# A change to a kernel

A Trainium2 kernel in raw Bass for eight cores. Each change is traced through the code before it is run; then its result is given, and at the end why.

## The inputs

From the reference program:

~~~python
kernel_name = 'mk_prb_d1_jaxref_2048_1445ce'
def setup_inputs(seed: int = 0):
    np.random.seed(seed)
    _w = jnp.asarray
    def _L0_attn_setup():
        import jax, jax.numpy as jnp
        import numpy as np
        EPS = 1e-15
        HEAD_DIM = 32
        PAD_VAL = 1.0
        key = jax.random.key(seed)
        k1, k2, k3, k4 = jax.random.split(key, 4)
        B, N, C = (2, 4096, 2048)
        s = 1.0 / np.sqrt(C).astype(np.float32)
        x = jax.random.normal(k1, (B, N, C), jnp.float32)
        w_qkv = jax.random.normal(k2, (3 * C, C), jnp.float32) * s
        w_proj = jax.random.normal(k3, (C, C), jnp.float32) * s
        b_proj = jax.random.normal(k4, (C,), jnp.float32) * 0.01
        return {'x': x, 'w_qkv': w_qkv, 'w_proj': w_proj, 'b_proj': b_proj}
    _L0_attn_in = _L0_attn_setup()
    def _L0_ffn_setup():
        import jax, jax.numpy as jnp
        import numpy as np
        DIM = 2048
        HIDDEN = 8192
        GROUP = 64
        def _ternary_weight(w, group_size):
            wb = w.astype(jnp.bfloat16)
            wg = wb.reshape(-1, group_size)
            scale = jnp.clip(jnp.mean(jnp.abs(wg), axis=-1, keepdims=True), 1e-08, None)
            q = jnp.clip(jnp.round(wg / scale), -1.0, 1.0)
            qs = (q * scale).reshape(w.shape).astype(w.dtype)
            return w + jax.lax.stop_gradient(qs - w)
        def _rms_norm(x):
            eps = jnp.asarray(jnp.finfo(x.dtype).eps, x.dtype)
            ms = jnp.mean(jnp.square(x), axis=-1, keepdims=True)
            return x * jax.lax.rsqrt(ms + eps)
        key = jax.random.key(seed)
        k_x, k_fc, k_proj = jax.random.split(key, 3)
        x = jax.random.normal(k_x, (4, 4096, DIM), dtype=jnp.float32)
        W_fc = jax.random.normal(k_fc, (HIDDEN, DIM), dtype=jnp.float32) / np.sqrt(DIM)
        W_proj = jax.random.normal(k_proj, (DIM, HIDDEN), dtype=jnp.float32) / np.sqrt(HIDDEN)
        return {'x': x, 'W_fc': W_fc, 'W_proj': W_proj}
    _L0_ffn_in = _L0_ffn_setup()
    _d = {
        "L0_attn_x": _L0_attn_in["x"],
        "L0_attn_w_qkv": _L0_attn_in["w_qkv"],
        "L0_attn_w_proj": _L0_attn_in["w_proj"],
        "L0_attn_b_proj": _L0_attn_in["b_proj"],
        "L0_ffn_W_fc": _L0_ffn_in["W_fc"],
        "L0_ffn_W_proj": _L0_ffn_in["W_proj"],
    }
    _x0 = _d["L0_attn_x"]
    _d["L0_attn_x"] = jax.random.normal(jax.random.fold_in(jax.random.key(seed), 1), (4, 2048, 2048), dtype=_x0.dtype)
    del _x0
    return _d
~~~

## The kernel

This version passes the check below. Parts that the changes do not touch are left out, as marked.

~~~python
import numpy as np
import concourse.bass as bass
import concourse.mybir as mybir
from concourse.bass_utils import run_bass_kernel_spmd
F32 = mybir.dt.float32
BF16 = mybir.dt.bfloat16
ALU = mybir.AluOpType
ACT = mybir.ActivationFunctionType
AXX = mybir.AxisListType.X
C = 2048
TOK = 2048
OWN = 1024
HID = 8192
NCH = 8
NUNIT = 16 * NCH
RT = 5
RR = 4
LN_EPS = 1e-5
ATT_EPS = 1e-15
RMS_EPS = float(np.finfo(np.float32).eps)
KV_X = [0, 1, 5, 6, 3, 4, 7]
KV_C = {1: 0, 4: 0, 5: 1, 6: 1}
NPROD = 28
def up_order():
    out = []
    for c in range(NCH):
        if c == 0:
            out += [(0, i, 0) for i in range(4)] + [(0, i, 1) for i in range(4)]
            out += [(0, i, t) for i in range(4, 8) for t in range(2)]
        else:
            out += [(c, i, t) for i in range(8) for t in range(2)]
    return out
UP = up_order()
def kv_tile(tt):
    m, i = divmod(tt, 4)
    n, blk = divmod(m, 2)
    pb, idx = divmod(n, 7)
    return pb, idx, blk, i
NTT = NPROD * 8
CTILES = [tt for tt in range(NTT) if kv_tile(tt)[1] in KV_C]
CIDX = {tt: k for k, tt in enumerate(CTILES)}
def build_program():
    nc = bass.Bass("TRN2", target_bir_lowering=False)
    def din(name, shape, dt=F32):
        return nc.dram_tensor(name, shape, dt, kind="ExternalInput").ap()
    def dint(name, shape, dt):
        return nc.dram_tensor(name, shape, dt, kind="Internal").ap()
    xd = din("xd", [16, 128, C])
    xr = din("xr", [16, 128, OWN])
    w1d = din("w1d", [64, 128, 16 * 128])
# ... lines 51 to 55 left out
    y = nc.dram_tensor("y", [16, 128, OWN], F32, kind="ExternalOutput").ap()
# ... lines 57 to 59 left out
    F0 = K0 + 8192
    def at(name, shape, dt, off):
        return nc.alloc_sbuf_tensor_at(name, [128] + shape, dt, offset=off)
# ... lines 63 to 65 left out
    st = at("st", [2, 24], F32, K0 + 6784)
    mv = at("mv", [2, 2], F32, K0 + 6976)
    sd = at("sd", [2, 1], F32, K0 + 7008)
    rs = at("rs", [2, 1], F32, K0 + 7040)
    nb = at("nb", [2, 1], F32, K0 + 7072)
    ks = at("ks", [16], F32, K0 + 7104)
    xnh = at("xnh", [16, OWN], BF16, F0)
# ... lines 73 to 75 left out
    trn = [at(f"trn{i}", [2048], BF16, F0 + 98304 + 4096 * i) for i in range(RT)]
    raw = [at(f"raw{i}", [2048], BF16, (F0 + 118784 + 4096 * i) if i < 3 else F0 + 200192) for i in range(RR)]
    pos = at("pos", [2048], BF16, F0 + 131072)
    neg = at("neg", [2048], BF16, F0 + 135168)
    s1 = at("s1", [256], F32, F0 + 139264)
    s1t = at("s1t", [256], F32, F0 + 140288)
    sg = at("sg", [32], F32, K0 + 7168)
    sgb = at("sgb", [32], BF16, K0 + 7296)
    sc = at("sc", [256], BF16, F0 + 141312)
    hf = at("hf", [256], BF16, F0 + 141824)
    nh = at("nh", [256], BF16, F0 + 142336)
    rt = [at(f"rt{i}", [512], F32, F0 + 142848 + 2048 * i) for i in range(2)]
    gt = [at(f"gt{i}", [512], F32, F0 + 146944 + 2048 * i) for i in range(2)]
    qt = [at(f"qt{i}", [512], F32, F0 + 151040 + 2048 * i) for i in range(2)]
    stg = [at(f"stg{i}", [512], F32, F0 + 155136 + 2048 * i) for i in range(4)]
    gs = [at(f"gs{i}", [512], F32, F0 + 163328 + 2048 * i) for i in range(2)]
    M0 = F0 + 167424
    xt = [at(f"xt{i}", [C], F32, M0 + 8192 * i) for i in range(2)]
    bnc = at("bnc", [2, 16, 256], BF16, M0 + 16384)
    bgx = [at(f"bgx{i}", [4, 2, 512], BF16, M0 + 8192 * i) for i in range(2)]
    bgf = [at(f"bgf{i}", [512], F32, M0 + 16384 + 2048 * i) for i in range(4)]
    bgo = at("bgo", [4, 2, 512], BF16, M0 + 24576)
    wr = [at(f"wr{i}", [8, 512], F32, F0 + 16384 * i) for i in range(4)]
    xo = [at(f"xo{i}", [8, 2, 512], BF16, F0 + o) for i, o in enumerate((118784, 65536, 81920))]
    wo = [at(f"wo{i}", [2, 8, 512], BF16, M0 + 16384 * i) for i in range(2)]
    u2 = at("u2", [8, 512], F32, F0 + 98304)
    u3 = at("u3", [8, 512], F32, F0 + 142848)
    cc = [at(f"cc{i}", [512], F32, F0 + 114688 + 2048 * i) for i in range(2)]
    kvt = [at(f"kvt{i}", [1056], BF16, F0 + 135168 + 2112 * i) for i in range(3)]
    t2 = at("t2", [2, 512], F32, F0 + 200192)
    bdh = at("bdh", [16, 128], BF16, F0 + 159232)
    bdl = at("bdl", [16, 128], BF16, F0 + 163328)
    wqr = [at(f"wqr{i}", [16, 128], F32, M0 + 16384 * i) for i in range(2)]
    wqo = [at(f"wqo{i}", [2, 16, 128], BF16, M0 + 16384 * i + 8192) for i in range(2)]
    xqh = at("xqh", [16, OWN], BF16, F0)
    xql = at("xql", [16, OWN], BF16, F0 + 32768)
# ... lines 112 to 115 left out
    qh = [at(f"qh{i}", [512], BF16, F0 + 149504 + 1024 * i) for i in range(3)]
    ql = [at(f"ql{i}", [512], BF16, F0 + 152576 + 1024 * i) for i in range(3)]
    rec = at("rec", [512], F32, F0 + 143360)
    att = [at(f"att{i}", [512], F32, F0 + 145408 + 2048 * i) for i in range(2)]
    fa = [at(f"fa{i}", [512], F32, F0 + 2048 * i) for i in range(3)]
    fx = [at(f"fx{i}", [512], F32, F0 + 6144 + 2048 * i) for i in range(3)]
    ft = at("ft", [512], F32, F0 + 12288)
    fo = [at(f"fo{i}", [512], F32, F0 + 14336 + 2048 * i) for i in range(3)]
    pb = [nc.alloc_psum_tensor(f"pb{i}", [128, 512], F32) for i in range(8)]
    def S(name):
        return nc.alloc_semaphore(name)
    s_cst = S("s_cst")
    s_x = [S("s_x0"), S("s_x1")]
    s_mv = S("s_mv")
    s_sd = S("s_sd")
    s_rs = S("s_rs")
    s_nrm = S("s_nrm")
    s_lnt = S("s_lnt")
    s_lnh = S("s_lnh")
    s_lnl = S("s_lnl")
    s_xst = S("s_xst")
    s_pst = S("s_pst")
    s_bgx = [S("s_bgx0"), S("s_bgx1")]
    s_pl = S("s_pl")
    s_bgh = S("s_bgh")
    s_bgl = S("s_bgl")
    s_bgs = S("s_bgs")
    s_raw = [S(f"s_raw{i}") for i in range(RR)]
    s_rf = S("s_rf")
    s_trn = S("s_trn")
# ... lines 146 to 178 left out
    s_nd = S("s_nd")
    s_at = S("s_at")
    s_ah = S("s_ah")
    s_al = S("s_al")
    s_fl = [S(f"s_fl{i}") for i in range(3)]
    s_out = [S(f"s_out{i}") for i in range(3)]
    LNP = {8 + 16 * (i // 4) + 2 * (i % 4): 8 + i for i in range(8)}
    BG = {34 + 5 * b + i: (b, i) for b in range(16) for i in range(5)}
    def is_up(u):
        return u % 16 < 8
    def up_groups(u):
        return [n for n, (c, i, t) in enumerate(UP) if 16 * c + i == u]
    def x_dst(t, q):
        if t < 8:
            return (xnh[:, 4 * q:4 * q + 4, 128 * t:128 * t + 128],
                    xnl[:, 4 * q:4 * q + 4, 128 * t:128 * t + 128])
        b = 128 * (t % 2)
        return (bnc[:, 0, 4 * q:4 * q + 4, b:b + 128],
                bnc[:, 1, 4 * q:4 * q + 4, b:b + 128])
    def b4(p):
        return p[:].rearrange("p (k t) -> p k t", k=4)
    def quarters(u):
        return (16, 128) if is_up(u) else (8, 256)
    with nc.Block() as block:
        @block.sync
        def _(e):
            e.dma_start(out=ct[:].rearrange("p a b -> p (a b)"), in_=cst[:, :]).then_inc(s_cst, 16)
            e.dma_start(out=bp[:], in_=bpd[:, :]).then_inc(s_cst, 16)
            def load_x(t):
                if t >= 2:
                    e.wait_ge(s_lnt, 4 * (t - 1))
                e.dma_start(out=xt[t % 2][:], in_=xd[t, :, :]).then_inc(s_x[t % 2], 16)
            def store_own(half):
                e.wait_ge(s_lnl, 16 * (half + 1))
                for f in range(2):
                    for k, src in enumerate((xnh, xnl)):
                        e.dma_start(out=xop[0, 2 * half + f, :, :, k, :],
                                    in_=src[:, 8 * f:8 * f + 8, 512 * half:512 * half + 512]
                                    ).then_inc(s_xst, 16)
            def store_peer(q):
                e.wait_ge(s_lnl, 4 * (10 + 2 * q))
                half, part = divmod(q, 2)
                for f in range(2):
                    for k in range(2):
                        e.dma_start(out=xop[1, 2 * half + f, :, :, k, 256 * part:256 * part + 256],
                                    in_=bnc[:, k, 8 * f:8 * f + 8, :]).then_inc(s_pst, 16)
# ... lines 225 to 228 left out
            for t in range(8, 16):
                load_x(t)
                if t == 8:
                    store_own(1)
                if t >= 10 and t % 2 == 0:
                    store_peer((t - 10) // 2)
            store_peer(3)
# ... lines 236 to 254 left out
            for m in range(2 * NPROD):
                n, blk = divmod(m, 2)
                if m == 0:
                    e.wait_ge(s_trn, NUNIT)
                elif m == 1:
                    e.wait_ge(s_dn, 32 * NCH)
# ... lines 261 to 275 left out
            def load_f(f):
                o, th = divmod(f, 2)
                if f >= 3:
                    e.wait_ge(s_qe, 32 + f - 2)
                e.dma_start(out=fa[f % 3][:], in_=acc[o, th, :, :]).then_inc(s_fl[f % 3], 16)
                e.dma_start(out=fx[f % 3][:], in_=xr[o, :, 512 * th:512 * th + 512]
                            ).then_inc(s_fl[f % 3], 16)
# ... lines 283 to 291 left out
            for i in range(3):
                e.wait_ge(s_out[i], 16 * len(range(i, 32, 3)))
        @block.gpsimd
        def _(e):
            def load_raw(u):
                if u >= NUNIT:
                    return
                if u >= RR:
                    e.wait_ge(s_rf, u - RR + 1)
                c, i = divmod(u, 16)
                src = w1d[8 * c + i, :, :] if i < 8 else w2d[8 * c + i - 8, :, :]
                e.dma_start(out=raw[u % RR][:], in_=src).then_inc(s_raw[u % RR], 16)
            def add_q(n):
                th = UP[n][2]
                before = [k for k in range(n) if UP[k][2] == th]
                e.wait_ge(s_q, n + 1)
                if before:
                    e.wait_ge(s_qa, before[-1] + 1)
                e.tensor_tensor(gs[th][:], gs[th][:], qt[n % 2][:], ALU.add).then_inc(s_qa, 1)
            def accumulate(k):
                o, th = divmod(k % 32, 2)
                e.wait_ge(s_dne, k + 1)
                if k < 32:
                    e.dma_start(out=acc[o, th, :, :], in_=stg[k % 4][:]).then_inc(s_acc[k % 4], 16)
                else:
                    e.dma_start(out=acc[o, th, :, :], in_=stg[k % 4][:],
                                accum_op=ALU.add).then_inc(s_acc[k % 4], 16)
            def sums(b, i, h):
                src = bgx[b % 2]
                f0, f1, f2, f3 = bgf
                if i < 2:
                    if i == 0 and h == 0:
                        e.wait_ge(s_bgx[b % 2], 16 * (b // 2 + 1))
                        if b:
                            e.wait_ge(s_bgl, b)
                    f, o = ((f0, 0), (f1, 2), (f2, 3), (f3, 1))[2 * i + h]
                    e.tensor_tensor(f[:], src[:, o, 0, :], src[:, o, 1, :], ALU.add).then_inc(s_pl, 1)
                elif i == 2 and h == 0:
                    e.wait_ge(s_pl, 12 * b + 4)
                    e.tensor_tensor(f2[:], f2[:], f1[:], ALU.add).then_inc(s_pl, 1)
                elif i == 2:
                    e.tensor_tensor(f1[:], f0[:], f1[:], ALU.subtract).then_inc(s_pl, 1)
                elif i == 3 and h == 0:
                    e.wait_ge(s_pl, 12 * b + 6)
                    e.tensor_tensor(f0[:], f2[:], f0[:], ALU.subtract).then_inc(s_pl, 1)
                elif i == 3:
                    e.wait_ge(s_pl, 12 * b + 7)
                    e.tensor_tensor(f3[:], f3[:], f0[:], ALU.subtract).then_inc(s_pl, 1)
                else:
                    e.wait_ge(s_bgh, 2 * b + h + 1)
                    for o, f in ((0, f2), (2, f1)) if h == 0 else ((1, f0), (3, f3)):
                        e.tensor_tensor(bgo[:, o, 1, :], f[:], bgo[:, o, 0, :], ALU.subtract).then_inc(s_pl, 1)
                    if h:
                        e.wait_ge(s_pl, 12 * b + 12)
                        e.engine_nop().then_inc(s_bgl, 1)
            def load_w(p, i):
                e.dma_start(out=wr[i][:].rearrange("p k t -> p (k t)"), in_=wkv[p, i, :, :]
                            ).then_inc(s_wr[i], 16)
            for u in range(RR):
                load_raw(u)
            e.memset(gs[0][:], 0.0).then_inc(s_gz, 1)
            e.memset(gs[1][:], 0.0).then_inc(s_gz, 1)
            e.wait_ge(s_gz, 2)
            for u in range(RR, 6):
                load_raw(u)
            for n in range(4):
                add_q(n)
            for u in range(NUNIT):
                load_raw(u + 6)
                if is_up(u):
                    for h, n in enumerate(up_groups(u)):
                        if n >= 4:
                            add_q(n)
                        if u in BG:
                            sums(*BG[u], h)
                else:
                    for k in range(4):
                        accumulate(32 * (u // 16) + 4 * (u % 16 - 8) + k)
                        if u in BG and k < 2:
                            sums(*BG[u], k)
                if 120 <= u < 124:
                    e.wait_ge(s_up, len(UP))
                    load_w(0, (0, 2, 1, 3)[u - 120])
            for p in range(1, 4):
                for i, last in ((1, 3), (2, 4), (0, 5), (3, 6)):
                    e.wait_ge(s_wop, 4 * (7 * (p - 1) + last + 1))
                    load_w(p, i)
            for o in range(32):
                if o < 2:
                    e.wait_ge(s_kvp, 8 * (NPROD - 1 + o))
                else:
                    e.wait_ge(s_wqs, o - 1)
                e.dma_start(out=wqr[o % 2][:].rearrange("p k t -> p (k t)"), in_=wqd[o, :, :]
                            ).then_inc(s_wqr[o % 2], 16)
        @block.tensor
        def _(e):
            e.wait_ge(s_cst, 32)
            def transposes(t, qs=range(4)):
                e.wait_ge(s_nrm, t + 1)
                for q in qs:
                    if 4 * t + q >= 2:
                        e.wait_ge(s_lnl, 4 * t + q - 1)
                    for k in range(4):
                        r = e.transpose(pb[6 + q % 2][:, 128 * k:128 * k + 128],
                                        xt[t % 2][:, 512 * q + 128 * k:512 * q + 128 * k + 128],
                                        ct[:, 1, :])
                    r.then_inc(s_lnt, 1)
            def up(n):
                c, i, th = UP[n]
                u = 16 * c + i
                e.wait_ge(s_trn, u + 1)
                e.wait_ge(s_lnl, 16 * (th + 1))
                if n >= 3:
                    e.wait_ge(s_upe, n - 2)
                w = trn[u % RT][:].rearrange("p (k t) -> p k t", k=16)
                t = slice(512 * th, 512 * th + 512)
                for k in range(16):
                    e.matmul(pb[n % 3][:], w[:, k, :], xnh[:, k, t], start=(k == 0), stop=False)
                    r = e.matmul(pb[n % 3][:], w[:, k, :], xnl[:, k, t], start=False, stop=(k == 15))
                r.then_inc(s_up, 1)
            def down(k):
# ... lines 413 to 415 left out
                e.wait_ge(s_trn, u + 1)
                if k >= 3:
                    e.wait_ge(s_dne, k - 2)
                w = trn[u % RT][:].rearrange("p (k t) -> p k t", k=8)
                t = slice(512 * th, 512 * th + 512)
                for j in range(8):
                    if r32 < 2:
                        e.wait_ge(s_lo, 16 * c + (2 * j + 1 + th if c else 15 + th))
                    lhs = w[:, j, 128 * (o % 2):128 * (o % 2) + 128]
                    e.matmul(pb[3 + k % 3][:], lhs, hh[:, j, t], start=(j == 0), stop=False)
                    r = e.matmul(pb[3 + k % 3][:], lhs, hl[:, j, t], start=False, stop=(j == 7))
                r.then_inc(s_dn, 1)
            transposes(0)
            transposes(1)
            transposes(2)
            transposes(3)
            up(0)
            transposes(4)
            up(1)
            transposes(5)
            up(2)
            transposes(6)
            up(3)
            transposes(7)
            for i in range(4):
                up(4 + i)
            for u in range(4, NUNIT):
                if is_up(u):
                    for n in up_groups(u):
                        up(n)
                else:
                    for k in range(4):
                        down(32 * (u // 16) + 4 * (u % 16 - 8) + k)
                        if k == 1 and u in LNP:
                            transposes(LNP[u], (0, 1))
                        if k == 1 and u - 1 in LNP:
                            transposes(LNP[u - 1], (2, 3))
                if u == 123:
                    e.wait_ge(s_qa, len(UP))
                    for th in range(2):
                        e.matmul(pb[6 + th][:], ct[:, 0, :], gs[th][:], start=True, stop=True
                                 ).then_inc(s_ms, 1)
            def vk(k):
                p, idx, blk, i = kv_tile(CTILES[k])
                ch = KV_C[idx]
                first = blk == 0 and i == 0 and idx in (1, 5)
                last = blk == 1 and i == 3 and idx in (4, 6)
                e.wait_ge(s_kvl, k + 1)
                if first and p:
                    e.wait_ge(s_vke, 4 * p + 1)
                elif first:
                    e.wait_ge(s_msr, 2)
                t = kvt[k % 3]
# ... lines 469 to 496 left out
            def attend(f):
                g, th = divmod(f, 2)
                if f == 0:
                    e.wait_ge(s_dnm, 1)
                e.wait_ge(s_qe, f + 1)
                if f >= 2:
                    e.wait_ge(s_at, f - 1)
                for ps, ah, al in ((pb[3 + f % 2], bdh, bdl), (pb[5 + f % 2], dnh, dnl)):
                    e.matmul(ps[:], ah[:, g, :], qh[f % 3][:], start=True, stop=False)
                    e.matmul(ps[:], al[:, g, :], qh[f % 3][:], start=False, stop=False)
                    r = e.matmul(ps[:], ah[:, g, :], ql[f % 3][:], start=False, stop=True)
                r.then_inc(s_nd, 1)
            e.wait_ge(s_xq, 16 * 8)
            for f in range(64):
# ... lines 511 to 522 left out
                for k in range(16):
                    if f == 32 and k in (3, 8):
                        attend(30 if k == 3 else 31)
                    if f in (32, 33) and k >= 14:
                        e.wait_ge(s_al, f - 3 + 2 * (k - 14))
                    e.matmul(pb[f % 3][:], w[:, 0, k, :], xh[:, k, t], start=(k == 0), stop=False)
                    e.matmul(pb[f % 3][:], w[:, 1, k, :], xh[:, k, t], start=False, stop=False)
                    r = e.matmul(pb[f % 3][:], w[:, 0, k, :], xl[:, k, t], start=False, stop=(k == 15))
                r.then_inc(s_qp, 1)
                if f == 0:
                    while done < len(CTILES):
                        vk(done)
                        done += 1
                if 2 <= f < 32:
                    attend(f - 2)
        @block.vector
        def _(e):
            def stats(t):
                b = t % 2
                e.wait_ge(s_x[b], 16 * (t // 2 + 1))
                for k in range(4):
                    e.bn_stats(st[:, b, 6 * k:6 * k + 6], xt[b][:, 512 * k:512 * k + 512])
                e.drain()
                e.bn_aggr(mv[:, b, :], st[:, b, :]).then_inc(s_mv, 1)
            def scale(t):
                b = t % 2
                e.wait_ge(s_sd, t + 1)
                e.reciprocal(rs[:, b, :], sd[:, b, :])
                e.drain()
                e.tensor_scalar(nb[:, b, :], mv[:, b, 0:1], -1.0, rs[:, b, :], ALU.mult, ALU.mult
                                ).then_inc(s_rs, 1)
            def low(t, qs=range(4)):
                for q in qs:
                    hi, lo = x_dst(t, q)
                    e.wait_ge(s_lnh, 4 * t + q + 1)
                    e.tensor_tensor(lo, b4(pb[6 + q % 2]), hi, ALU.subtract).then_inc(s_lnl, 1)
            def ternary(u, between=None):
                if u >= NUNIT:
                    if between:
                        between()
                    return
                a, n = quarters(u)
                def v(t):
                    return t[:].rearrange("p (k t) -> p k t", k=a)
                def bc(t):
                    return t[:, 0:n].rearrange("p (o t) -> p o t", o=1).broadcast_to([128, a, n])
                m = 64 // a
                w = v(raw[u % RR])
                if u:
                    e.wait_ge(s_trn, u)
                e.wait_ge(s_raw[u % RR], 16 * (u // RR + 1))
                e.tensor_reduce(s1[:, 0:n], raw[u % RR][:].rearrange("p (k t) -> p t k", k=a),
                                AXX, ALU.add, apply_absolute_value=True)
                e.drain()
                e.transpose(s1t[:, 0:n], s1[:, 0:n])
                e.drain()
                e.tensor_reduce(sg[:], s1t[:, 0:n].rearrange("p (g m) -> p g m", m=m), AXX, ALU.add)
                e.drain()
                e.tensor_scalar(sgb[:], sg[:], 1.0 / 64.0, 1e-8, ALU.mult, ALU.max)
                e.drain()
                e.transpose(sc[:, 0:n].rearrange("p (g m) -> p g m", m=m),
                            sgb[:].rearrange("p (g o) -> p g o", o=1).broadcast_to([128, 32, m]))
                e.drain()
                e.tensor_scalar(hf[:, 0:n], sc[:, 0:n], 0.5, None, ALU.mult)
                e.tensor_scalar(nh[:, 0:n], sc[:, 0:n], -0.5, None, ALU.mult)
                e.drain()
                e.tensor_tensor(v(pos), w, bc(hf), ALU.is_gt)
                e.tensor_tensor(v(neg), w, bc(nh), ALU.is_lt).then_inc(s_rf, 1)
                if between:
                    between()
                e.drain()
                e.tensor_tensor(pos[:], pos[:], neg[:], ALU.subtract)
                e.drain()
                if u >= RT:
                    v0 = u - RT
                    if is_up(v0):
                        e.wait_ge(s_up, max(up_groups(v0)) + 1)
                    else:
                        e.wait_ge(s_dn, 32 * (v0 // 16) + 4 * (v0 % 16 - 8) + 4)
                e.tensor_tensor(v(trn[u % RT]), v(pos), bc(sc), ALU.mult).then_inc(s_trn, 1)
            def square_low(n):
                c, i, th = UP[n]
                t = slice(512 * th, 512 * th + 512)
                e.wait_ge(s_hi, n + 1)
                e.tensor_tensor(hl[:, i, t], gt[n % 2][:], hh[:, i, t], ALU.subtract).then_inc(s_lo, 1)
            def prep_add(n, q):
                p, idx = divmod(n, 7)
# ... lines 610 to 615 left out
                if idx == 2:
                    e.tensor_tensor(a[:, s, :], b[:, s, :], a[:, s, :], ALU.subtract)
                    e.drain()
                    if n or q:
                        e.wait_ge(s_wop, 4 * n + q)
                    e.tensor_tensor(t2[:], c[:, s, :], a[:, s, :], ALU.subtract).then_inc(s_wa, 1)
                elif idx == 3:
                    e.tensor_tensor(b[:, s, :], c[:, s, :], b[:, s, :], ALU.subtract).then_inc(s_wa, 1)
                elif idx == 4:
                    e.tensor_tensor(d[:, s, :], d[:, s, :], c[:, s, :], ALU.subtract)
                    e.drain()
                    e.tensor_tensor(d[:, s, :], d[:, s, :], a[:, s, :], ALU.add).then_inc(s_wa, 1)
                else:
                    e.engine_nop().then_inc(s_wa, 1)
            def w_piece(n, q):
                s = slice(2 * q, 2 * q + 2)
                src = {0: wr[0], 1: wr[2], 3: wr[1], 4: wr[2], 5: wr[0], 6: wr[3]}
                return t2[:] if n % 7 == 2 else src[n % 7][:, s, :]
            def prep_low(n, q):
                s = slice(2 * q, 2 * q + 2)
                e.wait_ge(s_wh, 4 * n + q + 1)
                e.tensor_tensor(wo[n % 2][:, 1, s, :], w_piece(n, q), wo[n % 2][:, 0, s, :],
                                ALU.subtract).then_inc(s_wop, 1)
            stats(0)
            scale(0)
            stats(1)
            scale(1)
            low(0)
            stats(2)
            scale(2)
            low(1)
            ternary(0)
            stats(3)
            scale(3)
            low(2)
            low(3)
            ternary(1)
            stats(4)
            scale(4)
            stats(5)
            scale(5)
            ternary(2)
            low(4)
            ternary(3)
            low(5)
            square_low(0)
            stats(6)
            scale(6)
            low(6)
            square_low(1)
            stats(7)
            scale(7)
            low(7)
            square_low(2)
            square_low(3)
            for u in range(NUNIT):
                if u < 4:
                    ns = [4 + u]
                else:
                    ns = up_groups(u) if is_up(u) else []
                if u in LNP:
                    stats(LNP[u])
                    scale(LNP[u])
                if len(ns) == 2:
                    ternary(u + 4, lambda n=ns[0]: square_low(n))
                    square_low(ns[1])
                else:
                    ternary(u + 4)
                    for n in ns:
                        square_low(n)
                if u in LNP:
                    low(LNP[u], (0, 1))
                if u - 1 in LNP:
                    low(LNP[u - 1], (2, 3))
                if u >= 124:
                    prep_add(0, u - 124)
                    prep_low(0, u - 124)
                if u == 125:
                    for th in range(2):
                        e.wait_ge(s_ms, th + 1)
                        e.tensor_scalar(rsr[:, th, :], pb[6 + th][:], 1.0 / HID, None, ALU.mult
                                        ).then_inc(s_msv, 1)
                if u == 127:
# ... lines 699 to 714 left out
            def kv_low(k):
                t, c = kvt[k % 3], cc[k % 2]
                e.wait_ge(s_kvh, k + 1)
                e.scalar_tensor_tensor(t[:, 256:512], c[:, 0:256], 0.0, t[:, 0:256],
                                       ALU.max, ALU.subtract)
                v = t[:, 512:776].rearrange("p (g t) -> p g t", g=2)
                e.tensor_tensor(t[:, 776:1032].rearrange("p (g t) -> p g t", g=2),
                                c[:, 256:512].rearrange("p (g t) -> p g t", g=2), v[:, :, 0:128],
                                ALU.subtract).then_inc(s_kvl, 1)
            def heads_low(p):
                for ch in range(2):
                    for gi in range(2):
                        g, ps = 8 * ch + 2 * p + gi, pb[4 + 2 * ch + gi]
                        e.wait_ge(s_vkh, 4 * p + 2 * ch + gi + 1)
                        for j in range(4):
                            r = slice(32 * j, 32 * j + 32)
                            e.tensor_tensor(bdl[r, g, r], ps[r, r], bdh[r, g, r], ALU.subtract)
                        e.tensor_copy(ks[:, g:g + 1], ps[:, 128:129]).then_inc(s_vke, 1)
            def w_low(o):
                e.wait_ge(s_wqh, o + 1)
                e.tensor_tensor(wqo[o % 2][:, 1, :, :], wqr[o % 2][:], wqo[o % 2][:, 0, :, :],
                                ALU.subtract).then_inc(s_wqs, 1)
            pend = None
            for tt in range(NTT):
# ... lines 739 to 788 left out
            def attend(f):
                e.wait_ge(s_nd, f + 1)
                e.tensor_scalar(rec[:], pb[5 + f % 2][:], ATT_EPS, None, ALU.add)
                e.drain()
                e.reciprocal(rec[:], rec[:])
                e.drain()
                if f >= 2:
                    e.wait_ge(s_ah, f - 1)
                e.tensor_tensor(att[f % 2][:], pb[3 + f % 2][:], rec[:], ALU.mult).then_inc(s_at, 1)
            def att_low(f):
                g, th = divmod(f, 2)
                t = slice(512 * th, 512 * th + 512)
                e.wait_ge(s_ah, f + 1)
                e.tensor_tensor(atl[:, g, t], att[f % 2][:], ath[:, g, t], ALU.subtract).then_inc(s_al, 1)
            w_low(1)
            for f in range(32):
                e.wait_ge(s_qh, f + 1)
                e.scalar_tensor_tensor(ql[f % 3][:], pb[f % 3][:], 0.0, qh[f % 3][:],
                                       ALU.max, ALU.subtract).then_inc(s_qe, 1)
                if f >= 3:
                    att_low(f - 3)
# ... lines 810 to 819 left out
            for f in range(32):
# ... lines 821 to 826 left out
                e.wait_ge(s_qp, 32 + f + 1)
                e.tensor_tensor(ft[:], pb[(32 + f) % 3][:], ft[:], ALU.add)
                e.drain()
                if f >= 3:
                    e.wait_ge(s_out[f % 3], 16 * (f // 3))
                e.scalar_tensor_tensor(fo[f % 3][:], ft[:], bp[:, o:o + 1], fx[f % 3][:],
                                       ALU.add, ALU.add).then_inc(s_qe, 1)
                if th == 1 and 18 + o < 32:
                    w_low(18 + o)
        @block.scalar
        def _(e):
            e.wait_ge(s_cst, 32)
            def normalise(t):
                b = t % 2
                e.wait_ge(s_mv, t + 1)
                e.activation(sd[:, b, :], mv[:, b, 1:2], ACT.Sqrt, bias=bp[:, 16:17]).then_inc(s_sd, 1)
                e.wait_ge(s_rs, t + 1)
                e.activation(xt[b][:], xt[b][:], ACT.Identity, bias=nb[:, b, :], scale=rs[:, b, :]
                             ).then_inc(s_nrm, 1)
            def high(t, qs=range(4)):
                for q in qs:
                    hi, lo = x_dst(t, q)
                    e.wait_ge(s_lnt, 4 * t + q + 1)
                    if t >= 10 and t % 2 == 0 and q == 0:
                        e.wait_ge(s_pst, 64 * ((t - 8) // 2))
                    e.copy(hi, b4(pb[6 + q % 2])).then_inc(s_lnh, 1)
            def square(n):
                c, i, th = UP[n]
                t = slice(512 * th, 512 * th + 512)
                e.wait_ge(s_up, n + 1)
                e.activation(rt[n % 2][:], pb[n % 3][:], ACT.Relu).then_inc(s_upe, 1)
                e.drain()
                if n >= 2:
                    e.wait_ge(s_lo, n - 1)
                e.activation(gt[n % 2][:], rt[n % 2][:], ACT.Square)
                e.activation(hh[:, i, t], rt[n % 2][:], ACT.Square).then_inc(s_hi, 1)
                e.drain()
                if n >= 2:
                    e.wait_ge(s_qa, n - 1)
                e.activation(qt[n % 2][:], gt[n % 2][:], ACT.Square).then_inc(s_q, 1)
            def copy_out(k):
                e.wait_ge(s_dn, k + 1)
                if k >= 4:
                    e.wait_ge(s_acc[k % 4], 16 * (k // 4))
                e.copy(stg[k % 4][:], pb[3 + k % 3][:]).then_inc(s_dne, 1)
            def sums_high(b, h):
                e.wait_ge(s_pl, 12 * b + 6 + 2 * h)
                if b and h == 0:
                    e.wait_ge(s_bgs, 16 * b)
                for o, f in ((0, bgf[2]), (2, bgf[1])) if h == 0 else ((1, bgf[0]), (3, bgf[3])):
                    r = e.copy(bgo[:, o, 0, :], f[:])
                r.then_inc(s_bgh, 1)
            def prep_high(n, q):
                s = slice(2 * q, 2 * q + 2)
                src = {0: wr[0], 1: wr[2], 3: wr[1], 4: wr[2], 5: wr[0], 6: wr[3]}
                piece = t2[:] if n % 7 == 2 else src[n % 7][:, s, :]
                e.wait_ge(s_wa, 4 * n + q + 1)
                if n == 0 and q == 0:
                    e.wait_ge(s_bgs, 16 * 16)
                if n >= 2 and q == 0:
                    e.wait_ge(s_kvp, 8 * (n - 1))
                e.copy(wo[n % 2][:, 0, s, :], piece).then_inc(s_wh, 1)
            normalise(0)
            normalise(1)
            high(0)
            normalise(2)
            high(1)
            normalise(3)
            high(2)
            high(3)
            normalise(4)
            normalise(5)
            square(0)
            high(4)
            square(1)
            high(5)
            normalise(6)
            square(2)
            high(6)
            normalise(7)
            square(3)
            high(7)
            for u in range(NUNIT):
                if u in BG and BG[u][1] >= 3:
                    b, i = BG[u]
                    sums_high(b, i - 3)
                if u < 4:
                    square(4 + u)
                elif is_up(u):
                    for n in up_groups(u):
                        square(n)
                else:
                    if u in LNP:
                        normalise(LNP[u])
                    for k in range(4):
                        copy_out(32 * (u // 16) + 4 * (u % 16 - 8) + k)
                        if k == 1 and u in LNP:
                            high(LNP[u], (0, 1))
                        if k == 1 and u - 1 in LNP:
                            high(LNP[u - 1], (2, 3))
                if u >= 124:
                    prep_high(0, u - 124)
                if u == 126:
                    for th in range(2):
                        e.wait_ge(s_msv, th + 1)
                        e.activation(rsr[:, th, :], rsr[:, th, :], ACT.Sqrt, bias=bp[:, 17:18]
                                     ).then_inc(s_msr, 1)
            def kv_high(k):
                t, c = kvt[k % 3], cc[k % 2]
                e.wait_ge(s_kve, CTILES[k] + 1)
                if k == 0:
                    e.wait_ge(s_vke, 1)
                if k >= 3:
                    e.wait_ge(s_vk, k - 2)
                e.activation(t[:, 0:256], c[:, 0:256], ACT.Relu)
                v = t[:, 512:776].rearrange("p (g t) -> p g t", g=2)
                e.copy(v[:, :, 0:128], c[:, 256:512].rearrange("p (g t) -> p g t", g=2)).then_inc(s_kvh, 1)
            def heads_high(p):
                for ch in range(2):
                    for gi in range(2):
                        g, ps = 8 * ch + 2 * p + gi, pb[4 + 2 * ch + gi]
                        e.wait_ge(s_vk, 32 * (p + 1))
                        for j in range(4):
                            r = slice(32 * j, 32 * j + 32)
                            q = e.copy(bdh[r, g, r], ps[r, r])
                        q.then_inc(s_vkh, 1)
            def w_high(o):
                e.wait_ge(s_wqr[o % 2], 16 * (o // 2 + 1))
                if o >= 2:
                    e.wait_ge(s_qp, 2 * (o - 1))
                e.copy(wqo[o % 2][:, 0, :, :], wqr[o % 2][:]).then_inc(s_wqh, 1)
            for tt in range(NTT):
                p, idx, blk, i = kv_tile(tt)
# ... lines 960 to 968 left out
            def att_high(f):
                g, th = divmod(f, 2)
                t = slice(512 * th, 512 * th + 512)
                e.wait_ge(s_at, f + 1)
                e.copy(ath[:, g, t], att[f % 2][:]).then_inc(s_ah, 1)
            heads_high(3)
            w_high(1)
            for f in range(32):
                e.wait_ge(s_qp, f + 1)
                if f >= 3:
                    e.wait_ge(s_nd, f - 2)
                e.activation(qh[f % 3][:], pb[f % 3][:], ACT.Relu).then_inc(s_qh, 1)
                if f >= 2:
                    att_high(f - 2)
# ... lines 983 to 989 left out
def unlay(yc):
    return yc.reshape(C, OWN).T
def lay_weights(wqkv, wproj, wfc, wdn, bias):
    f = np.float32
    w1 = wfc.reshape(NCH, 128, 8, 128, 16).transpose(0, 2, 3, 4, 1)
# ... lines 995 to 1014 left out
def lay_tokens(x, core):
    b, half = divmod(core, 2)
    own, peer = x[b, half * OWN:(half + 1) * OWN], x[b, (1 - half) * OWN:(2 - half) * OWN]
    both = np.concatenate([own, peer])
    xd = np.ascontiguousarray(both.reshape(16, 128, 128, 16).transpose(0, 1, 3, 2)).reshape(16, 128, C)
    xr = np.ascontiguousarray(own.T).reshape(16, 128, OWN)
    return dict(xd=xd, xr=xr)
# ... lines 1022 to 1036 left out
~~~

## The check

Each version is built for the chip and then run in the instruction-level simulator with its race detector on. The run must end, and the outputs must be finite and agree with the reference within bounds. A version can fail by a data race, a semaphore race, a deadlock, NaN or inf, wrong values, a read of memory that it has not written, or a refusal by the build. The simulator fills memory that was never written with NaN and refuses most reads of bytes that still belong to an earlier tile.

## Change 1, to the kernel above

~~~diff
--- before.py
+++ after.py
@@ -22,14 +22,16 @@
 KV_C = {1: 0, 4: 0, 5: 1, 6: 1}
 NPROD = 28
 def up_order():
-    out = []
+    out = [(0, 0, 0), (0, 1, 0), (0, 0, 1), (0, 1, 1)]
     for c in range(NCH):
-        if c == 0:
-            out += [(0, i, 0) for i in range(4)] + [(0, i, 1) for i in range(4)]
-            out += [(0, i, t) for i in range(4, 8) for t in range(2)]
-        else:
-            out += [(c, i, t) for i in range(8) for t in range(2)]
+        out += [(c, i, t) for i in range(2 if c == 0 else 0, 8) for t in range(2)]
     return out
+def made_in(u):
+    if u < 8:
+        return {2: [3, 4], 3: [5], 4: [6], 5: [7, 8], 6: [9], 7: [10]}[u]
+    if u < 12:
+        return [u + 3]
+    return [15, 16] if u == 12 else [u + 4]
 UP = up_order()
 def kv_tile(tt):
     m, i = divmod(tt, 4)
@@ -91,6 +93,8 @@
     gs = [at(f"gs{i}", [512], F32, F0 + 163328 + 2048 * i) for i in range(2)]
     M0 = F0 + 167424
     xt = [at(f"xt{i}", [C], F32, M0 + 8192 * i) for i in range(2)]
+    xown = [xt[0], xt[1], at("xa0", [C], F32, F0 + 65536), at("xa1", [C], F32, F0 + 73728),
+            at("xb0", [C], F32, M0 + 16384), at("xb1", [C], F32, M0 + 24576), xt[0], xt[1]]
     bnc = at("bnc", [2, 16, 256], BF16, M0 + 16384)
     bgx = [at(f"bgx{i}", [4, 2, 512], BF16, M0 + 8192 * i) for i in range(2)]
     bgf = [at(f"bgf{i}", [512], F32, M0 + 16384 + 2048 * i) for i in range(4)]
@@ -125,7 +129,7 @@
     def S(name):
         return nc.alloc_semaphore(name)
     s_cst = S("s_cst")
-    s_x = [S("s_x0"), S("s_x1")]
+    s_x = [S(f"s_x{i}") for i in range(6)]
     s_mv = S("s_mv")
     s_sd = S("s_sd")
     s_rs = S("s_rs")
@@ -188,6 +192,12 @@
         return u % 16 < 8
     def up_groups(u):
         return [n for n, (c, i, t) in enumerate(UP) if 16 * c + i == u]
+    def x_src(t):
+        if t < 6:
+            return xown[t], s_x[t], 16
+        return xt[t % 2], s_x[t % 2], 16 * ((t - 2) // 2)
+    def ln_bank(t, q):
+        return pb[(6, 7, 3, 4)[q]] if t < 8 else pb[6 + q % 2]
     def x_dst(t, q):
         if t < 8:
             return (xnh[:, 4 * q:4 * q + 4, 128 * t:128 * t + 128],
@@ -205,9 +215,12 @@
             e.dma_start(out=ct[:].rearrange("p a b -> p (a b)"), in_=cst[:, :]).then_inc(s_cst, 16)
             e.dma_start(out=bp[:], in_=bpd[:, :]).then_inc(s_cst, 16)
             def load_x(t):
-                if t >= 2:
+                if 6 <= t < 8:
+                    e.wait_ge(s_lnt, 4 * (t - 5))
+                elif t >= 8:
                     e.wait_ge(s_lnt, 4 * (t - 1))
-                e.dma_start(out=xt[t % 2][:], in_=xd[t, :, :]).then_inc(s_x[t % 2], 16)
+                buf, sem, _ = x_src(t)
+                e.dma_start(out=buf[:], in_=xd[t, :, :]).then_inc(sem, 16)
             def store_own(half):
                 e.wait_ge(s_lnl, 16 * (half + 1))
                 for f in range(2):
@@ -347,21 +360,28 @@
             def load_w(p, i):
                 e.dma_start(out=wr[i][:].rearrange("p k t -> p (k t)"), in_=wkv[p, i, :, :]
                             ).then_inc(s_wr[i], 16)
-            for u in range(RR):
-                load_raw(u)
+            load_raw(0)
             e.memset(gs[0][:], 0.0).then_inc(s_gz, 1)
             e.memset(gs[1][:], 0.0).then_inc(s_gz, 1)
+            e.wait_ge(s_x[1], 16)
+            load_raw(1)
+            e.wait_ge(s_x[3], 16)
+            load_raw(2)
+            load_raw(3)
             e.wait_ge(s_gz, 2)
-            for u in range(RR, 6):
-                load_raw(u)
-            for n in range(4):
-                add_q(n)
-            for u in range(NUNIT):
+            load_raw(4)
+            load_raw(5)
+            add_q(0)
+            add_q(1)
+            load_raw(6)
+            add_q(2)
+            add_q(3)
+            load_raw(7)
+            for u in range(2, NUNIT):
                 load_raw(u + 6)
                 if is_up(u):
                     for h, n in enumerate(up_groups(u)):
-                        if n >= 4:
-                            add_q(n)
+                        add_q(n)
                         if u in BG:
                             sums(*BG[u], h)
                 else:
@@ -389,11 +409,15 @@
             def transposes(t, qs=range(4)):
                 e.wait_ge(s_nrm, t + 1)
                 for q in qs:
-                    if 4 * t + q >= 2:
+                    if 1 <= t < 8:
+                        e.wait_ge(s_lnl, 4 * t + q - 3)
+                    elif t == 8:
+                        e.wait_ge(s_lnl, 29 + q if q < 2 else 31 + q)
+                    elif t > 8:
                         e.wait_ge(s_lnl, 4 * t + q - 1)
                     for k in range(4):
-                        r = e.transpose(pb[6 + q % 2][:, 128 * k:128 * k + 128],
-                                        xt[t % 2][:, 512 * q + 128 * k:512 * q + 128 * k + 128],
+                        r = e.transpose(ln_bank(t, q)[:, 128 * k:128 * k + 128],
+                                        x_src(t)[0][:, 512 * q + 128 * k:512 * q + 128 * k + 128],
                                         ct[:, 1, :])
                     r.then_inc(s_lnt, 1)
             def up(n):
@@ -425,21 +449,16 @@
                     e.matmul(pb[3 + k % 3][:], lhs, hh[:, j, t], start=(j == 0), stop=False)
                     r = e.matmul(pb[3 + k % 3][:], lhs, hl[:, j, t], start=False, stop=(j == 7))
                 r.then_inc(s_dn, 1)
-            transposes(0)
-            transposes(1)
-            transposes(2)
-            transposes(3)
+            for t in range(4):
+                transposes(t)
             up(0)
             transposes(4)
             up(1)
-            transposes(5)
+            for t in range(5, 8):
+                transposes(t)
             up(2)
-            transposes(6)
             up(3)
-            transposes(7)
-            for i in range(4):
-                up(4 + i)
-            for u in range(4, NUNIT):
+            for u in range(2, NUNIT):
                 if is_up(u):
                     for n in up_groups(u):
                         up(n)
@@ -539,9 +558,10 @@
         def _(e):
             def stats(t):
                 b = t % 2
-                e.wait_ge(s_x[b], 16 * (t // 2 + 1))
+                buf, sem, count = x_src(t)
+                e.wait_ge(sem, count)
                 for k in range(4):
-                    e.bn_stats(st[:, b, 6 * k:6 * k + 6], xt[b][:, 512 * k:512 * k + 512])
+                    e.bn_stats(st[:, b, 6 * k:6 * k + 6], buf[:, 512 * k:512 * k + 512])
                 e.drain()
                 e.bn_aggr(mv[:, b, :], st[:, b, :]).then_inc(s_mv, 1)
             def scale(t):
@@ -555,7 +575,7 @@
                 for q in qs:
                     hi, lo = x_dst(t, q)
                     e.wait_ge(s_lnh, 4 * t + q + 1)
-                    e.tensor_tensor(lo, b4(pb[6 + q % 2]), hi, ALU.subtract).then_inc(s_lnl, 1)
+                    e.tensor_tensor(lo, b4(ln_bank(t, q)), hi, ALU.subtract).then_inc(s_lnl, 1)
             def ternary(u, between=None):
                 if u >= NUNIT:
                     if between:
@@ -636,53 +656,54 @@
                 e.wait_ge(s_wh, 4 * n + q + 1)
                 e.tensor_tensor(wo[n % 2][:, 1, s, :], w_piece(n, q), wo[n % 2][:, 0, s, :],
                                 ALU.subtract).then_inc(s_wop, 1)
+            ternary(0)
             stats(0)
             scale(0)
             stats(1)
             scale(1)
+            stats(2)
             low(0)
-            stats(2)
             scale(2)
+            stats(3)
             low(1)
-            ternary(0)
-            stats(3)
             scale(3)
             low(2)
+            stats(4)
             low(3)
+            scale(4)
             ternary(1)
-            stats(4)
-            scale(4)
             stats(5)
+            low(4)
             scale(5)
-            ternary(2)
-            low(4)
-            ternary(3)
-            low(5)
             square_low(0)
             stats(6)
+            low(5)
             scale(6)
-            low(6)
             square_low(1)
             stats(7)
+            low(6)
             scale(7)
             low(7)
+            ternary(2)
             square_low(2)
             square_low(3)
-            for u in range(NUNIT):
-                if u < 4:
-                    ns = [4 + u]
-                else:
-                    ns = up_groups(u) if is_up(u) else []
+            for u in range(2, NUNIT):
+                ns = up_groups(u) if is_up(u) else []
                 if u in LNP:
                     stats(LNP[u])
                     scale(LNP[u])
-                if len(ns) == 2:
-                    ternary(u + 4, lambda n=ns[0]: square_low(n))
+                units = made_in(u)
+                if len(units) == 2 and ns:
+                    ternary(units[0], lambda: square_low(ns[0]))
+                    ternary(units[1], lambda: square_low(ns[1]))
+                elif len(units) == 2:
+                    ternary(units[0])
+                    ternary(units[1])
+                elif ns:
+                    ternary(units[0], lambda: square_low(ns[0]))
                     square_low(ns[1])
                 else:
-                    ternary(u + 4)
-                    for n in ns:
-                        square_low(n)
+                    ternary(units[0])
                 if u in LNP:
                     low(LNP[u], (0, 1))
                 if u - 1 in LNP:
@@ -841,7 +862,8 @@
                 e.wait_ge(s_mv, t + 1)
                 e.activation(sd[:, b, :], mv[:, b, 1:2], ACT.Sqrt, bias=bp[:, 16:17]).then_inc(s_sd, 1)
                 e.wait_ge(s_rs, t + 1)
-                e.activation(xt[b][:], xt[b][:], ACT.Identity, bias=nb[:, b, :], scale=rs[:, b, :]
+                buf = x_src(t)[0]
+                e.activation(buf[:], buf[:], ACT.Identity, bias=nb[:, b, :], scale=rs[:, b, :]
                              ).then_inc(s_nrm, 1)
             def high(t, qs=range(4)):
                 for q in qs:
@@ -849,7 +871,7 @@
                     e.wait_ge(s_lnt, 4 * t + q + 1)
                     if t >= 10 and t % 2 == 0 and q == 0:
                         e.wait_ge(s_pst, 64 * ((t - 8) // 2))
-                    e.copy(hi, b4(pb[6 + q % 2])).then_inc(s_lnh, 1)
+                    e.copy(hi, b4(ln_bank(t, q))).then_inc(s_lnh, 1)
             def square(n):
                 c, i, th = UP[n]
                 t = slice(512 * th, 512 * th + 512)
@@ -893,26 +915,24 @@
             high(1)
             normalise(3)
             high(2)
+            normalise(4)
             high(3)
-            normalise(4)
-            normalise(5)
             square(0)
             high(4)
+            normalise(5)
             square(1)
             high(5)
             normalise(6)
-            square(2)
             high(6)
             normalise(7)
+            high(7)
+            square(2)
             square(3)
-            high(7)
-            for u in range(NUNIT):
+            for u in range(2, NUNIT):
                 if u in BG and BG[u][1] >= 3:
                     b, i = BG[u]
                     sums_high(b, i - 3)
-                if u < 4:
-                    square(4 + u)
-                elif is_up(u):
+                if is_up(u):
                     for n in up_groups(u):
                         square(n)
                 else:
~~~

### Trace

1. The diff, hunk by hunk.
   - `up_order` reorders the first groups of chunk 0; new `made_in(u)` lists which units vector makes in trip u.
   - `xown` adds xa0/xa1 (F0+65536, F0+73728) and xb0/xb1 (M0+16384, M0+24576).
   - `s_x` grows from two semaphores to six; `x_src` and `ln_bank` are new; own tiles now use banks 6, 7, 3, 4.
   - `load_x` waits change.
   - gpsimd: staged `load_raw`, `add_q` order, waits on `s_x[1]` and `s_x[3]`, loop from u=2.
   - tensor: new `s_lnl` counts, bank and source, order of transposes and up.
   - vector: `stats` source, `low` bank, prologue order, `made_in` loop.
   - scalar: `normalise` buffer, `high` bank, prologue order, loop from u=2.

2. Order of UP. By hand, n=0..3 are (0,0,0), (0,1,0), (0,0,1), (0,1,1), and n=4 is (0,2,0). Hence `up_groups(0)`=[0,2], `up_groups(1)`=[1,3], and `up_groups(u)`=[2u,2u+1] for u=2..7. The length is 4+12+7·16=128, as before. The last two groups of chunk 0 are still (7,0) and (7,1), so the wait `15 + th` in `down` keeps its meaning.

3. `made_in`: u=2 gives 3,4; 3→5; 4→6; 5→7,8; 6→9; 7→10; 8→11; 11→14; 12→15,16; 13→17. With ternary(0), (1) and (2) in the prologue, every unit appears once and in order. Units past 127 return through the `u >= NUNIT` line. The lambdas over `ns[0]` run inside the same trip, so late binding is harmless.

4. Counts of `s_x`. Tiles 0..5 each wait 16 on their own semaphore. Tile 6 waits 32 on s_x[0], tile 7 waits 32 on s_x[1], tile 8 waits 16·3=48, and tile 15 waits 16·6=96 on s_x[1], after loads 1, 7, 9, 11, 13, 15. Could gpsimd's `e.wait_ge(s_x[1], 16)` be met by a mix of loads 1 and 7? Load 7 waits `s_lnt` 8, which follows tile 1's transposes and so its full 16. The answer is no.

5. Buffers. xt[0] is reloaded for tile 6 after `s_lnt` 4, when tile 0 is transposed; xt[1] after 8. Load 8 waits 28, the end of tile 6. xb0 and xb1 fill the bytes of `bnc`, whose first write is high(8) in u=8, behind tile 5's transposes. The names at F0+65536 are declared on lines left out, so that overlap stays open here. `square(0)`, which is the first write to hh, follows up(0), and up(0) stands behind transposes(3) on the tensor queue. The hidden lines 225 to 228 hold the first loads; nothing is assumed of them.

6. PSUM. Transposes (t,q), 1≤t<8, wait `4 * t + q - 3`, the count after low(t-1,q); (1,0) waits 1 and (7,3) waits 28. Tile 8 waits 29 and 30 for banks 6 and 7, last read by low(7,0) and low(7,1), then 33 and 34 for its own first two pieces. For `down` on banks 3 and 4, the printed `s_lo` wait of at least 15 follows low(7) on vector. These counts fit the banks.

7. Statistics slots. nb and rs have two slots. scale(2) follows low(0), which rests on normalise(0); scale(3) follows low(1); scale(4) follows low(3), scale(5) low(4). stats(2) overwrites mv slot 0 after scale(0), which waited for Sqrt(0) through `s_sd`. No slot is overwritten early, but these orderings put a vector `low` in front of each `scale`, so the scalar order has to agree with them.

8. The queues side by side. The Trainium skill says that the ScalarE and VectorE queues are strict FIFO, so a blocked wait holds everything behind it.
   - Vector: ternary0, stats0, scale0, stats1, scale1, stats2, low0, scale2, stats3, low1, scale3, low2, stats4, low3, scale4, ternary1.
   - Scalar: normalise0, normalise1, high0, normalise2, high1, normalise3, high2, normalise4, high3, square0.
   - `normalise(t)` waits `s_mv` t+1, raises `s_sd`, then waits `e.wait_ge(s_rs, t + 1)`. `scale(t)` waits `s_sd` t+1 and raises `s_rs`. `low(t)` waits `e.wait_ge(s_lnh, 4 * t + q + 1)`, raised only by `high`.

9. First trips. normalise2 wants `s_rs` 3 from scale2, behind low0 on vector; low0 needs high0, which stands before normalise2 on scalar. It proceeds. normalise3 wants scale3, behind low1; high1 is before normalise3. It proceeds.

10. Does normalise4 proceed too? Vector passes low2 (`s_lnh` 12, since high2 is before normalise4) and stats4, giving `s_mv` 5. Scalar issues Sqrt for tile 4, `s_sd` becomes 5, then it waits `s_rs` ≥ 5 while the value is 4, after scale0 to scale3. The fifth increment is scale(4), which on vector stands after `low(3)`. low(3) at q=0 waits `s_lnh` ≥ 13, with the value at 12. The thirteenth increment is high(3), which on scalar stands after `normalise(4)`.

    So normalise4 waits for scale4, scale4 for low3, low3 for high3, and high3 for normalise4. In the old orders, low(3) and high(3) both preceded scale(4) and normalise(4); the scalar hunk moved normalise(4) ahead of high(3) while vector kept low(3) ahead of scale(4).

11. Can another increment break the cycle? `s_rs` is raised in `scale` and `s_lnh` in `high`; tiles past 4 come later on the same queues. Tensor and gpsimd raise neither in the printed code. Neither DMA timing nor the hidden sync lines help, because both blocked waits depend only on these two instruction streams.

12. Remaining places. With that cycle aside, normalise5 follows high4 and scale5 follows low4, which agrees; normalise6 with high5 and low5, and normalise7 with high6 and low6, agree as well. On gpsimd, load_raw(4) waits ternary(0) and load_raw(5) waits ternary(1). ternary(1) needs only raw[1], loaded after tile 1 lands, so no further cycle arises there.

13. Weighing. The cycle of step 10 is fixed by program order and counts, occurs on every schedule, and comes before the first `square`. Nothing earlier in the printed lines shows a race or a bad read. The forecast is that the run stops with scalar at `s_rs` 5 and vector at `s_lnh` 13, the other engines then starving behind them.

Verdict before the run: it deadlocks (chance of passing: 2 in 100).

### Result

The version deadlocked.

~~~text
DeadlockException: Deadlock detected!
simulate(): machine quiescent with 5 timeline(s) still parked — deadlock:
  Core 0: DVE waits for ACT, ACT waits for DVE.
  Core 0: DVE is stuck at I-21809 (EventSemaphore, just before kernel.py:578): s_lnh (Sem112) is 12 and must be >= 13. ACT I-27404 (TensorCopy, kernel.py:874) would add 1, but comes 3 instructions after I-27401, where ACT is stuck; 51 more instructions would add to it.
  Core 0: ACT is stuck at I-27401 (EventSemaphore, just before kernel.py:866): s_rs (Sem109) is 4 and must be >= 5. DVE I-21820 (TensorScalarPtr, kernel.py:572) would add 1, but comes 11 instructions after I-21809, where DVE is stuck; 11 more instructions would add to it.
  Core 0: PL is stuck at I-572 (EventSemaphore, just before kernel.py:316): s_rf (Sem126) is 1 and must be >= 2. DVE I-21837 (TensorTensor, kernel.py:610) would add 1, but comes 28 instructions after I-21809, where DVE is stuck; 126 more instructions would add to it.
  Core 0: SP is stuck at I-161 (EventSemaphore, just before kernel.py:228): s_lnl (Sem113) is 12 and must be >= 16. DVE I-21810 (TensorTensor, kernel.py:578) would add 1, but comes 1 instruction after I-21809, where DVE is stuck; 51 more instructions would add to it.
  Core 0: PE is stuck at I-2227 (EventSemaphore, just before kernel.py:433): s_lnl (Sem113) is 12 and must be >= 16. DVE I-21810 (TensorTensor, kernel.py:578) would add 1, but comes 1 instruction after I-21809, where DVE is stuck; 51 more instructions would add to it.
~~~

## Trying a fix

Step 10 of the trace found this fault. DVE's wait for `s_lnh` 13 is q=0 of `low(3)`; ACT's wait for `s_rs` 5 is inside `normalise(4)`. A repair must put `scale(4)` before `low(3)`, which keeps the earlier `normalise(4)`. The other printed prologue pairs agree.

~~~diff
--- before.py
+++ after.py
@@ -670,6 +670,6 @@
             low(2)
             stats(4)
+            scale(4)
             low(3)
-            scale(4)
             ternary(1)
             stats(5)
~~~

`scale(4)` now needs only `s_sd` 5, which `normalise(4)` raises before its wait, so `high(3)` and `low(3)` follow. Slot 0 of `rs` and `nb` stays safe: `low(2)` waited for `high(2)`, which stands behind `normalise(2)`. Counts of `s_lnl` and `s_rs` are unchanged. The risk is a fault hidden so far, in the staged `load_raw` and `made_in` order or the left-out loads and layout; the printed counts agree, so a pass is likely. Chance of passing: 87 in 100.

The patched version passed the check.

The pass confirms that the cycle is gone, with no further one under the check; the patched version was not run on a chip. The patch cures the fault with no added wait. It gives up only the place of `low(3)` ahead of `scale(4)`. "A repair must put `scale(4)` before `low(3)`" is too strong: moving `high(3)` ahead of `normalise(4)` on scalar also opens the cycle, but takes back the earlier `normalise(4)`.

## Why change 1 failed

The rule that decides is in-order issue: the Trainium skill's PSUM page gives the ScalarE and VectorE queues as strict FIFO, so two queues that signal each other need agreeing orders. Before the change, `high(3)` and `low(3)` stood ahead of `normalise(4)` and `scale(4)` on both, which kept these waits satisfiable. A chip would hang too (not run).

The trace in hindsight. Step 10 decided it. Three statements are false, none bearing on the cause. Step 5: "The names at F0+65536 are declared on lines left out"; one of them is printed, since `xo` places `xo1` at F0 + 65536. Step 7: "put a vector `low` in front of each `scale`"; `scale(0)` and `scale(1)` have none, so it holds from `scale(2)` on. Step 12: "ternary(1) needs only raw[1]"; it also has `e.wait_ge(s_trn, u)` for 1, which ternary(0) raises earlier on vector. The pass of the patched version bears out, for the simulator, step 12's claim of no further cycle, and shows no fault from step 5's open overlap at F0+65536, which rested in part on left-out lines.

To carry over. When the prologues of two in-order engines that signal each other are reordered, write both queues side by side and check that, for each wait, the increment it needs does not stand behind the other engine's wait for an increment that comes after this wait in this engine's own queue: here `normalise(4)` before `high(3)` required `scale(4)` before `low(3)`.
